# Graph layer: edge-network messages summed per node, then normalised

A Trainium2 kernel in raw Bass, and a series of changes to it. Each change is traced through the code, then its result is given.

Edges are taken in 208 groups of 512, spread over five chunks. For each group TensorE, ScalarE and VectorE build edge weights in `ps_w` (W1, softplus, W2), a one-hot of `dst` ids gathers node rows into `ps_x`, and `multiply` writes the products to `msg`, whose rows are scattered into the DRAM tensor `messages` at `row_idx`. There each chunk is sorted into 49 blocks of 128 `src` nodes; two buffers alternate between chunks, and zeros are filled from `least` upward in each block for chunks 0 and 1 only. `load_region` reads whole blocks back and `sum_block` adds their rows per node with a one-hot of lane numbers, which carry `c * P` so that an earlier chunk's rows never match; counted semaphores order each hand-over, and `general_path` runs when `flag` is set. With the check's 6250 nodes chunk 0 has 258 tiles (33,024 rows), chunks 1 and 2 have 259 each, and `buffer_rows` is 33,152.

## The inputs

The reference program's inputs, by name, type and shape:

~~~text
x: float32 [6250, 128]
src: int32 [106250]
dst: int32 [106250]
edge_attr_128: float32 [106250, 128]
L0_gnn_W1: float32 [128, 128]
L0_gnn_b1: float32 [128]
L0_gnn_W2: float32 [128, 128]
L0_gnn_b2: float32 [128]
~~~

## The kernel

This version passes the check below. Parts that the changes do not touch are left out, as marked.

~~~python
import math
from contextlib import ExitStack
from itertools import groupby
import numpy as np
import concourse.bass as bass
from concourse import mybir
P = 128
TILES = 4
GROUP = P * TILES
DEPTH = 4
ROUND = 4
COLS = ROUND * TILES
LN2 = math.log(2.0)
EPS = 1e-5
SPLITS = 3
BLOCKS = 49
KINDS = BLOCKS + 1
WIDTH = P + 4
CHUNKS = (52, 52, 52, 36, 16)
SIGMAS = 5.5
DRIFT = 60
FILL_ROWS = 12
ENGINES = 16
BUFFERS = 2
ITEM_TILES = 6
ITEM_BLOCKS = 4
REGIONS = 4
HOTS = 4
def gnn_program(nc, x, src, dst, edge, w1, b1, w2, b2, out):
    fp32, bf16 = mybir.dt.float32, mybir.dt.bfloat16
    i32, u16, u8 = mybir.dt.int32, mybir.dt.uint16, mybir.dt.uint8
    ALU, ACT, AX = mybir.AluOpType, mybir.ActivationFunctionType, mybir.AxisListType
    nodes, feat = x.shape
    edges = edge.shape[0]
    assert feat == P and -(-nodes // P) == BLOCKS
    groups = -(-edges // GROUP)
    whole = edges // GROUP
    assert groups == whole + 1 and sum(CHUNKS) == groups
    last_start = edges - GROUP
    repeated = whole * GROUP - last_start
    max_base = nodes - P
    late_groups = groups - P
    tail = nodes - P * (BLOCKS - 1)
    rounds = groups // ROUND
# ... lines 45 to 47 left out
    def first_group(c):
        return sum(CHUNKS[:c])
    def chunk_of(g):
        return next(c for c in range(chunk_n) if g < first_group(c + 1))
    def loops(c, b, margin):
        n0, n1 = (first_group(h) * GROUP * nodes / edges for h in (c, c + 1))
        low = max(b * P, n0 - margin if c else 0)
        return max(0, min((b + 1) * P, nodes, n1 + margin) - low)
    def share(c, b):
        n = CHUNKS[c] * GROUP - (repeated if c == chunk_n - 1 else 0)
        return n * (edges - nodes) / edges * min(P, nodes - b * P) / nodes
    def tiles_of(c, b):
        if b == BLOCKS:
            return 2 if c == chunk_n - 1 else 0
        mean = share(c, 0)
        most = mean + SIGMAS * math.sqrt(mean) + loops(c, min(b, BLOCKS - 2), DRIFT)
        return math.ceil(most / P)
    def cap(c, b):
        return P * tiles_of(c, b)
    def least(c, b):
        mean = share(c, b)
        low = max(0, mean - SIGMAS * math.sqrt(mean) + loops(c, b, -DRIFT))
        return cap(c, b) - math.ceil((cap(c, b) - low) / FILL_ROWS) * FILL_ROWS
    def extra(c):
        n = [tiles_of(c, b) for b in range(BLOCKS)]
        more = [b for b in range(BLOCKS) if n[b] > min(n)]
        assert max(n) == min(n) + 1 and more == list(range(more[0], more[0] + len(more)))
        return min(n), more[0], len(more)
    def rows_of(c):
        return sum(cap(c, b) for b in range(KINDS))
    buffer_rows = max(rows_of(c) for c in range(chunk_n))
    def chunk_row(c):
        return c % BUFFERS * buffer_rows
    def block_row(c, b):
        return chunk_row(c) + sum(cap(c, a) for a in range(b))
    sorted_rows = BUFFERS * buffer_rows + max(CHUNKS) * GROUP
    items = []
    for c in range(chunk_n):
        for k, same in groupby(range(BLOCKS), lambda b: tiles_of(c, b)):
            same = list(same)
            n = min(ITEM_TILES // k, ITEM_BLOCKS)
            items += [(c, b, min(n, same[-1] + 1 - b), k) for b in same[::n]]
    first_item = [next(i for i, item in enumerate(items) if item[0] == c) for c in range(chunk_n)]
    first_item.append(len(items))
    ctx = ExitStack()
    with ctx:
        def sb(name, shape, dtype):
            return ctx.enter_context(nc.sbuf_tensor(name, shape, dtype))
        def bank(name):
            return ctx.enter_context(nc.psum_tensor(name, [P, GROUP], fp32))
        def sem(name):
            return ctx.enter_context(nc.semaphore(name))
        def sems(name, n):
            return [sem(f"{name}{k}") for k in range(n)]
        messages = nc.dram_tensor("messages", (sorted_rows, WIDTH), fp32, kind="Internal").ap()
        dst_ids = nc.dram_tensor("dst_ids", (groups, GROUP), u8, kind="Internal").ap()
        dst_full = nc.dram_tensor("dst_full", (groups, GROUP), u16, kind="Internal").ap()
        src_ids = nc.dram_tensor("src_ids", (groups, GROUP), u16, kind="Internal").ap()
        spare = -(-(BLOCKS * P + 1 + P - nodes) // FILL_ROWS)
        table_rows = nodes + spare * FILL_ROWS
        table = nc.dram_tensor("table", (table_rows, feat), fp32, kind="Internal").ap()
        ident = sb("ident", [P, P], fp32)
# ... lines 110 to 116 left out
        lane_row = sb("lane_row", [P, chunk_n * P], fp32)
        kind_row = sb("kind_row", [P, KINDS], bf16)
        zeros = sb("zeros", [P, FILL_ROWS * WIDTH], fp32)
        w1_sb = sb("w1_sb", [P, P], fp32)
        w2_sb = sb("w2_sb", [P, P], fp32)
# ... lines 122 to 129 left out
        id_n = (P, late_groups)
        id_in = [sb(f"id_in{k}", [n, 2, GROUP], i32) for k, n in enumerate(id_n)]
        id_out = [sb(f"id_out{k}", [n, GROUP], u8) for k, n in enumerate(id_n)]
        src_f = [sb(f"src_f{k}", [n, GROUP], fp32) for k, n in enumerate(id_n)]
        repeated_ids = sb("repeated_ids", [1, repeated], i32)
        lo = sb("lo", [P, 2], fp32)
        hi = sb("hi", [P, 2], fp32)
        base_f = sb("base_f", [P, 2], fp32)
        base_diag = sb("base_diag", [P, groups], fp32)
        span = sb("span", [P, 2], fp32)
# ... lines 140 to 149 left out
        lane_of = sb("lane_of", [P, groups * TILES], fp32)
        kind_hot = sb("kind_hot", [P, 2, max_cols * KINDS], bf16)
        by8 = sb("by8", [P, max_rounds, 8, KINDS], bf16)
        counts = sb("counts", [P, 2, max_rounds, KINDS], bf16)
        counts_so_far = sb("counts_so_far", [P, 2, max_rounds, KINDS], bf16)
        equal = sb("equal", [P, 2, max_rounds, COLS], bf16)
        earlier = sb("earlier", [P, max_rounds, COLS], bf16)
        offset = sb("offset", [P, 2, max_cols], fp32)
        chosen = sb("chosen", [P, COLS, KINDS], fp32)
        rank_sum = sb("rank_sum", [P, 2, COLS], fp32)
        row_idx = sb("row_idx", [P, groups * TILES], i32)
# ... lines 161 to 163 left out
        window_x = sb("window_x", [P, DEPTH, feat], fp32)
        onehot = sb("onehot", [P, 2, GROUP], fp32)
        softlog = sb("softlog", [P, 2, GROUP], fp32)
        soft = sb("soft", [P, 2, GROUP], fp32)
# ... lines 168 to 291 left out
            begin = first_group(c + 1) + 8
            stretch = CHUNKS[c + 1] - (9 if c < chunk_n - 2 else 2)
            item_step += [begin + i * stretch // n for i in range(n)]
        items_at = {s: [i for i in range(loop_items) if item_step[i] == s]
                    for s in range(steps + 8)}
        assert all(sum(items[i][2] for i in mine) <= ITEM_BLOCKS and len(mine) <= min(HOTS, REGIONS)
                   for mine in items_at.values())
        last_step = max(steps, max(item_step) + 2)
        last_n = items[-1][2]
        out_stores = len(items) - loop_items + (last_n > 1)
        def slot(g):
            return g % DEPTH, g // DEPTH
        def scattered_by(g):
            return [16 * TILES * ((g - b) // DEPTH + 1) for b in range(DEPTH)]
        def columns(c):
            return slice(first_group(c) * TILES, first_group(c + 1) * TILES)
        def hot_view(c):
            n = CHUNKS[c] * TILES
            return kind_hot[:, c % 2, 0:KINDS * n].rearrange("p (n b) -> p n b", b=KINDS)
        def out_views(b0, n):
            return out[b0 * P:(b0 + n) * P, :].rearrange("(b l) f -> l b f", l=P)
        def fills(c, rows_at_once):
            found = []
            for (low, high), same in groupby(range(BLOCKS), lambda b: (least(c, b), cap(c, b))):
                same = list(same)
                for b in same[::ENGINES]:
                    n = min(ENGINES, same[-1] + 1 - b)
                    place = messages[block_row(c, b):block_row(c, b + n), :].rearrange(
                        "(b r) w -> b r w", b=n)
                    step = rows_at_once if n > 1 else high - low
                    for r0 in range(low, high, step):
                        r1 = min(high, r0 + step)
                        found.append((
                            place[:, r0:r1, :].rearrange("b (m r) w -> b m (r w)", r=FILL_ROWS),
                            zeros[0:n, :].unsqueeze(1).broadcast_to(
                                [n, (r1 - r0) // FILL_ROWS, FILL_ROWS * WIDTH])))
            r0, r1 = chunk_row(c) + rows_of(c), chunk_row(c) + buffer_rows
            if r1 > r0:
                r = (r1 - r0) // 32
                assert r <= FILL_ROWS
                found.append((messages[r0:r1, :].rearrange("(p r) w -> p (r w)", p=32),
                              zeros[0:32, 0:r * WIDTH]))
            return found
        fills_of = [fills(c, FILL_ROWS * (4 if c else 100)) for c in range(BUFFERS)]
        def lane_parts(k):
            j0, j1 = k * P * TILES, (k * P + id_n[k]) * TILES
            both = [(c, slice(max(j0, columns(c).start), min(j1, columns(c).stop))) for c in range(chunk_n)]
            return [(c, part) for c, part in both if part.start < part.stop]
        def region_view(i):
            c, b, n, k = items[i]
            return messages[block_row(c, b):block_row(c, b + n), :].rearrange(
                "(b p k) w -> p b (k w)", b=n, p=P)
        def region_tile(i):
            c, b, n, k = items[i]
            return region[:, i % REGIONS, 0:n * k, :].rearrange("p (b k) w -> p b (k w)", b=n)
        def last_bank(i):
            return (ps_y, ps_t, ps_h[0], ps_h[1])[(i - loop_items) % 4]
        def counted_at(c):
            return first_group(c) // ROUND + 2
        def ranks_until(r):
            return r + sum(counted_at(c) < r for c in range(chunk_n))
        PIECES = 8
        piece_at = {}
        for c in range(chunk_n - 1):
            every = max(1, (CHUNKS[c] - 12) // PIECES)
            for j in range(PIECES):
                piece_at[first_group(c) + 4 + j * every] = (c + 1, j)
        @block.sync
        def _(sp):
            ids = (dst, src)
            def load_ids(k, j, arrived):
                if k == 0:
                    sp.dma_start(id_in[0][:, j, :], ids[j][0:P * GROUP].rearrange("(p e) -> p e", p=P)
                                 ).then_inc(arrived, 16)
                    return
                for p0, n in ((0, 64), (64, late_groups - 65)):
                    e0 = (P + p0) * GROUP
                    sp.dma_start(id_in[1][p0:p0 + n, j, :],
                                 ids[j][e0:e0 + n * GROUP].rearrange("(p e) -> p e", p=n)
                                 ).then_inc(arrived, 16)
                last = id_in[1][late_groups - 1:late_groups, j, :]
                if j == 0:
                    sp.dma_start(last, dst[last_start:edges].rearrange("(p e) -> p e", p=1)
                                 ).then_inc(arrived, 16)
                else:
                    sp.wait_ge(repeated_set, 1)
                    sp.dma_start(last[:, 0:repeated], repeated_ids[:, :]).then_inc(arrived, 16)
                    sp.dma_start(last[:, repeated:GROUP],
                                 src[last_start + repeated:edges].rearrange("(p e) -> p e", p=1)
                                 ).then_inc(arrived, 16)
            def save_ids(k):
                sp.wait_ge(ids_ready, k + 1)
                sp.dma_start(dst_ids[k * P:k * P + id_n[k], :], id_out[k][:, :]).then_inc(ids_saved, 16)
            def load_edges(g):
                b, rnd = slot(g)
                if g >= DEPTH:
                    sp.wait_ge(transposed, g - DEPTH + 1)
                start = last_start if g == whole else g * GROUP
                sp.dma_start(edge_sb[:, b, :, :].rearrange("p q f -> p (q f)"),
                             edge[start:start + GROUP, :].rearrange("(p q) f -> p (q f)", q=TILES)
                             ).then_inc(edge_in[b], 16)
            def load_rows(g):
                b, rnd = slot(g)
                if g >= DEPTH:
                    sp.wait_ge(onehot_ready, g - DEPTH + 1)
                if g in (0, P):
                    sp.wait_ge(ids_saved, 16 * (g // P + 1))
                sp.dma_start(id_rows[:, b, :],
                             dst_ids[g:g + 1, :].broadcast_to([P, GROUP])).then_inc(rows_in[b], 16)
            def load_window(g):
                b, rnd = slot(g)
                if g in (0, P):
                    sp.wait_ge(base_ready, g // P + 1)
                base = sp.value_load(base_row[0:1, g:g + 1], min_val=0, max_val=max_base)
                if g >= DEPTH:
                    sp.wait_ge(x_summed, g - DEPTH + 1)
                sp.dma_start(window_x[:, b, :], x[bass.ds(base, P), :]).then_inc(window_in[b], 16)
            def load_region(i):
                c = items[i][0]
                if i == first_item[c]:
                    for d, n in enumerate(scattered_by(first_group(c + 1) - 1)):
                        sp.wait_ge(scattered[d], n)
                if i >= REGIONS:
                    sp.wait_ge(y_summed, i - REGIONS + 1)
                sp.dma_start(region_tile(i), region_view(i)).then_inc(region_in[i % REGIONS], 16)
# ... lines 417 to 436 left out
            for s in range(last_step):
# ... lines 438 to 452 left out
                if s >= 4 and todo:
                    c, place, zero = todo.pop(0)
                    sp.dma_start(place, zero).then_inc(prefilled[c], 16)
            assert not todo
            for i in range(loop_items, len(items)):
# ... lines 458 to 480 left out
            def general_path():
# ... lines 482 to 485 left out
                sp.dma_start(table[nodes:table_rows, :].rearrange("(p r) f -> p (r f)", r=FILL_ROWS),
                             zeros[0:spare, 0:FILL_ROWS * feat]).then_inc(g_table_set, 16)
                sp.wait_ge(g_ids_saved, 64)
                general(0)
# ... lines 490 to 505 left out
        def _(pool):
# ... lines 507 to 509 left out
            for place, zero in fills_of[0]:
                pool.dma_start(place, zero).then_inc(prefilled[0], 16)
            pool.memset(ident[:, :], 0.0).then_inc(pool_const, 1)
            pool.memset(lower[:, :], 1.0).then_inc(pool_const, 1)
# ... lines 514 to 566 left out
            def general_path():
                pool.drain().then_inc(g_arrived, 1)
                pool.wait_ge(g_arrived, 5)
                pool.wait_ge(g_table_set, 32)
                general(0)
                with pool.Fori(1, whole) as g:
                    general(g)
                general(whole)
# ... lines 575 to 578 left out
        def _(act):
            nc.scalar.preload_act_table_set("natural_log_exp_and_others")
            def convert_src(k):
                act.wait_ge(src_in[k], (16, 64)[k])
                nc.scalar.activation(src_f[k][:, :], id_in[k][:, 1, :], ACT.Copy
                                     ).then_inc(src_ready, 1)
            convert_src(0)
            def copy_edge_t(g):
                act.wait_ge(transposed, g + 1)
                if g >= 2:
                    act.wait_ge(h_ready, g - 1)
                nc.scalar.activation(edge_t[:, g % 2, :], ps_t[:, :], ACT.Copy).then_inc(edge_t_ready, 1)
# ... lines 591 to 603 left out
            def copy_x_dst(g):
                act.wait_ge(x_summed, g + 1)
                if g >= 2:
                    act.wait_ge(msg_ready, g - 1)
                nc.scalar.activation(x_dst[:, g % 2, :], ps_x[:, :], ACT.Copy).then_inc(x_dst_ready, 1)
            def put_lanes(g):
                b, rnd = slot(g)
                if g == 0:
                    act.wait_ge(lanes_ready, len(lane_parts(0)))
                if g == P:
                    act.wait_ge(lanes_ready, len(lane_parts(0)) + len(lane_parts(1)))
                if g >= DEPTH:
                    act.wait_ge(scattered[b], 16 * TILES * rnd)
                nc.scalar.activation(msg[:, b, :, P:P + 1],
                                     lane_of[:, g * TILES:(g + 1) * TILES].unsqueeze(2), ACT.Copy
                                     ).then_inc(lane_put, 1)
# ... lines 620 to 639 left out
            def general(g):
                act.wait_ge(g_transposed, g + 1)
                nc.scalar.activation(edge_t[:, 0, :], ps_t[:, :], ACT.Copy).then_inc(g_edge_t, 1)
                act.wait_ge(g_h, g + 1)
                part = softlog[:, 0, :]
                nc.scalar.activation(part, ps_h[0][:, :], ACT.Abs, bias=b1_col[:, 0:1]).then_inc(g_abs, 1)
                act.wait_ge(g_abs, g + 1)
                nc.scalar.activation(part, part, ACT.Exp, scale=-1.0).then_inc(g_exp, 1)
                act.wait_ge(g_exp, g + 1)
                nc.scalar.activation(part, part, ACT.Ln, bias=one[:, 0:1]).then_inc(g_log, 1)
                act.wait_ge(g_comb, g + 1)
                nc.scalar.activation(soft[:, 1, :], ps_x[:, :], ACT.Copy).then_inc(g_summed, 1)
            def general_path():
                act.drain().then_inc(g_arrived, 1)
                act.wait_ge(g_arrived, 5)
                for n, (j, k) in enumerate(((0, 0), (0, 1), (1, 0), (1, 1))):
                    if n:
                        act.wait_ge(g_ids_saved, 16 * n)
                    nc.scalar.activation(id_words[0:id_n[k], :], id_in[k][:, j, :], ACT.Copy
                                         ).then_inc(g_ids_ready, 1)
                    act.wait_ge(g_ids_ready, n + 1)
# ... lines 661 to 675 left out
        def _(dve):
            done = [0]
            def then(ins):
                done[0] += 1
                ins.then_inc(prep, 1)
                dve.wait_ge(prep, done[0])
# ... lines 682 to 687 left out
            nc.vector.memset(over[:, :, :], 0.0).then_inc(dve_const, 1)
            nc.vector.memset(base_diag[:, :], 0.0).then_inc(dve_const, 1)
            nc.vector.memset(y_sb[:, BLOCKS - 1, :], 0.0).then_inc(dve_const, 1)
            dve.wait_ge(dve_const, 9)
            for row, of, n_chunks in ((most_row, cap, chunk_n), (least_row, least, BUFFERS)):
                for c in range(n_chunks):
                    for n, same in groupby(range(BLOCKS), lambda b: of(c, b)):
                        same = list(same)
                        done[0] += 1
                        nc.vector.memset(row[:, c, same[0]:same[-1] + 1], float(n)).then_inc(prep, 1)
            def find_base(k):
                n, g0 = id_n[k], k * P
                dve.wait_ge(dst_in[k], (16, 48)[k])
                then(nc.vector.tensor_reduce(lo[0:n, k:k + 1], id_in[k][:, 0, :], AX.X, ALU.min))
                then(nc.vector.tensor_reduce(hi[0:n, k:k + 1], id_in[k][:, 0, :], AX.X, ALU.max))
                then(nc.vector.tensor_scalar(base_f[:, k:k + 1], lo[:, k:k + 1], float(max_base), None,
                                             ALU.min))
                if k == 0:
                    dve.wait_ge(pool_const, 9)
                nc.vector.tensor_scalar(base_diag[0:n, g0:g0 + n], ident[0:n, 0:n],
                                        base_f[0:n, k:k + 1], None, ALU.mult).then_inc(diag_ready, 1)
                nc.vector.tensor_scalar(id_out[k][:, :], id_in[k][:, 0, :], base_f[0:n, k:k + 1], 255.0,
                                        ALU.subtract, ALU.min).then_inc(ids_ready, 1)
                dve.wait_ge(base_sum, k + 1)
                into = (ps_x, ps_y)[k]
                nc.vector.tensor_copy(base_row[:, g0:g0 + n], into[0:1, 0:n]).then_inc(base_ready, 1)
            def find_outside():
                then(nc.vector.tensor_tensor(span[:, :], hi[:, :], base_f[:, :], ALU.subtract))
                then(nc.vector.tensor_scalar(outside[:, :], span[:, :], float(P - 1), None, ALU.is_gt))
                nc.vector.tensor_reduce(outside_any[:, :], outside[:, :], AX.X, ALU.max
                                        ).then_inc(outside_ready, 1)
            def turn_src(k):
                n = id_n[k]
                cols = slice(k * P * TILES, (k * P + n) * TILES)
                dve.wait_ge(src_turned, k + 1)
                turned = (ps_w[0], ps_y)[k][:, :].rearrange("p (q g) -> p g q", q=TILES)[:, 0:n, :]
                then(nc.vector.tensor_copy(
                    node_i[:, cols].rearrange("p (g q) -> p g q", q=TILES), turned))
                then(nc.vector.tensor_scalar(row_idx[:, cols], node_i[:, cols], 7, None,
                                             ALU.arith_shift_right))
                then(nc.vector.tensor_copy(block_of[:, cols], row_idx[:, cols]))
                then(nc.vector.tensor_scalar(node_i[:, cols], node_i[:, cols], P - 1, None,
                                             ALU.bitwise_and))
                for c, part in lane_parts(k):
                    nc.vector.tensor_scalar(lane_of[:, part], node_i[:, part], float(c * P), None, ALU.add
                                            ).then_inc(lanes_ready, 1)
            def prepare(c, j):
                n = CHUNKS[c] * TILES
                r = n // COLS
                hots, kinds = hot_view(c), block_of[:, columns(c)]
                if j < 4:
                    j0, j1 = j * n // 4, (j + 1) * n // 4
                    nc.vector.tensor_tensor(
                        hots[:, j0:j1, :], kinds[:, j0:j1].unsqueeze(2).broadcast_to([P, j1 - j0, KINDS]),
                        kind_row[:, :].unsqueeze(1).broadcast_to([P, j1 - j0, KINDS]), ALU.is_equal
                    ).then_inc(prep, 1)
                    done[0] += 1
# ... lines 745 to 757 left out
                    for k in range(1, r):
                        then(nc.vector.tensor_tensor(
                            counts_so_far[:, c % 2, k, :], counts_so_far[:, c % 2, k - 1, :],
                            counts[:, c % 2, k - 1, :], ALU.add))
                else:
                    by_round = kinds.rearrange("p (r c) -> p r c", c=COLS)
                    if j == 6:
                        then(nc.vector.memset(earlier[:, 0:r, :], 0.0))
                    for d in (range(1, 8) if j == 6 else range(8, COLS)):
                        same = equal[:, d % 2, 0:r, d:COLS]
                        then(nc.vector.tensor_tensor(same, by_round[:, :, d:COLS],
                                                     by_round[:, :, 0:COLS - d], ALU.is_equal))
                        then(nc.vector.tensor_tensor(earlier[:, 0:r, d:COLS], earlier[:, 0:r, d:COLS],
                                                     same, ALU.add))
                    if j == 7:
                        k, b0, m = extra(c)
                        into = offset[:, c % 2, 0:n]
                        then(nc.vector.tensor_scalar(into, kinds, float(b0), 0.0, ALU.subtract, ALU.max))
                        then(nc.vector.tensor_scalar(into, into, float(m), float(P), ALU.min, ALU.mult))
                        then(nc.vector.tensor_tensor(into, into, earlier[:, 0:r, :].rearrange(
                            "p r c -> p (r c)"), ALU.add))
                        nc.vector.scalar_tensor_tensor(into, kinds, float(P * k), into,
                                                       ALU.mult, ALU.add).then_inc(chunk_ready, 1)
                        dve.wait_ge(chunk_ready, c + 1)
            def choose(r):
                c = chunk_of(r * ROUND)
                k = r - first_group(c) // ROUND
                dve.wait_ge(rank_ready, ranks_until(r) + 1)
                hots = hot_view(c)[:, k * COLS:(k + 1) * COLS, :]
                nc.vector.tensor_tensor(
                    chosen[:, :, :], ps_r[:, 0:KINDS].unsqueeze(1).broadcast_to([P, COLS, KINDS]),
                    hots, ALU.mult).then_inc(rank_taken, 1)
            def sum_chosen(r):
                c = chunk_of(r * ROUND)
                dve.wait_ge(rank_taken, ranks_until(r) + 1)
                nc.vector.tensor_reduce(rank_sum[:, r % 2, :], chosen[:, :, :], AX.X, ALU.add
                                        ).then_inc(rank_summed, 1)
            def place(r):
                c = chunk_of(r * ROUND)
                k = r - first_group(c) // ROUND
                dve.wait_ge(rank_summed, r + 1)
                nc.vector.scalar_tensor_tensor(
                    row_idx[:, r * COLS:(r + 1) * COLS], rank_sum[:, r % 2, :], float(chunk_row(c)),
                    offset[:, c % 2, k * COLS:(k + 1) * COLS], ALU.add, ALU.add
                ).then_inc(row_idx_ready, 1)
            def check_counts(c):
                dve.wait_ge(rank_ready, ranks_until(counted_at(c)) + 2)
                total = ps_r[0:1, 0:BLOCKS]
                if c < BUFFERS:
                    then(nc.vector.tensor_tensor(over[:, c, BLOCKS:2 * BLOCKS], total,
                                                 least_row[:, c, :], ALU.is_lt))
                nc.vector.tensor_tensor(over[:, c, 0:BLOCKS], total, most_row[:, c, :], ALU.is_gt
                                        ).then_inc(rank_taken, 1)
# ... lines 811 to 832 left out
            def make_onehot(g):
                b, rnd = slot(g)
                dve.wait_ge(rows_in[b], 16 * (rnd + 1))
                if g >= 2:
                    dve.wait_ge(x_summed, g - 1)
                nc.vector.tensor_scalar(onehot[:, g % 2, :], id_rows[:, b, :], lane[:, 0:1],
                                        None, ALU.is_equal).then_inc(onehot_ready, 1)
            def softplus(g):
                dve.wait_ge(log_ready, g + 1)
                if g >= 2:
                    dve.wait_ge(w_ready, g - 1)
                nc.vector.scalar_tensor_tensor(soft[:, g % 2, :], ps_h[g % 2][:, :], b1_neg[:, 0:1],
                                               softlog[:, g % 2, :], ALU.max, ALU.add
                                               ).then_inc(soft_ready, 1)
            def multiply(g):
                b, rnd = slot(g)
                dve.wait_ge(w_ready, g + 1)
                dve.wait_ge(x_dst_ready, g + 1)
                if g >= DEPTH:
                    dve.wait_ge(scattered[b], 16 * TILES * rnd)
                nc.vector.tensor_tensor(msg[:, b, :, 0:P],
                                        ps_w[g % 2][:, :].rearrange("p (q f) -> p q f", q=TILES),
                                        x_dst[:, g % 2, :].rearrange("p (q f) -> p q f", q=TILES),
                                        ALU.mult).then_inc(msg_ready, 1)
            def make_hot(i):
                c, _, n, k = items[i]
                dve.wait_ge(region_in[i % REGIONS], 16 * (i // REGIONS + 1))
                if i >= HOTS:
                    dve.wait_ge(y_summed, i - HOTS + 1)
                lanes = lane_row[:, c * P:(c + 1) * P].unsqueeze(1).broadcast_to([P, n * k, P])
                nc.vector.tensor_tensor(
                    hot[:, i % HOTS, 0:n * k, :], lanes,
                    region[:, i % REGIONS, 0:n * k, P:P + 1].broadcast_to([P, n * k, P]), ALU.is_equal
                ).then_inc(hot_ready, 1)
            def add_y(mine, sums):
                c, b = items[mine[0]][0:2]
                n = sum(items[i][2] for i in mine)
                if mine[0] == 0:
                    dve.wait_ge(x_in, 32)
                if c:
                    dve.wait_ge(y_added, first_item[c])
                dve.wait_ge(y_summed, mine[-1] + 1)
                rows = y_sb[:, b:b + n, :].rearrange("p b f -> p (b f)")
                nc.vector.tensor_tensor(rows, sums[:, 0:n * feat], rows, ALU.add
                                        ).then_inc(y_added, len(mine))
# ... lines 878 to 910 left out
            def statistics(i):
                _, b, n, _ = items[i]
                add_y([i], last_bank(i))
                dve.wait_ge(y_added, i + 1)
                for a in range(b, b + n):
                    nc.vector.bn_stats(stats[:, a, :], y_sb[:, a, :]).then_inc(stats_ready, 1)
            def aggregate(i):
                _, b, n, _ = items[i]
                dve.wait_ge(stats_ready, b + n)
                for a in range(b, b + n):
                    nc.vector.bn_aggr(mean_var[:, a, :], stats[:, a, :]).then_inc(mean_var_ready, 1)
            def scales(i):
                _, b, n, _ = items[i]
                dve.wait_ge(std_ready, b + n)
                nc.vector.reciprocal(rstd[:, b:b + n], std[:, b:b + n]).then_inc(rstd_ready, n)
                dve.wait_ge(rstd_ready, b + n)
                nc.vector.scalar_tensor_tensor(shift[:, b:b + n], mean_var[:, b:b + n, 0], -1.0,
                                               rstd[:, b:b + n], ALU.mult, ALU.mult
                                               ).then_inc(shift_ready, n)
# ... lines 930 to 969 left out
            def general_path():
                nc.vector.drain().then_inc(g_arrived, 1)
                dve.wait_ge(g_arrived, 5)
                then(nc.vector.tensor_scalar(trash_col[:, :], lane[:, :], float(BLOCKS * P + 1), None,
                                             ALU.add))
                general(0)
# ... lines 976 to 991 left out
            with dve.If(dve.value_load(flag[0:1, 0:1], min_val=0, max_val=1) == 1):
                general_path()
        @block.tensor
        def _(pe):
            def sum_base(k):
                n, g0 = id_n[k], k * P
                pe.wait_ge(diag_ready, k + 1)
                into = (ps_x, ps_y)[k]
                nc.tensor.matmul(into[:, 0:n], ones_f[0:n, :], base_diag[0:n, g0:g0 + n],
                                 start=True, stop=True).then_inc(base_sum, 1)
            def turn_src(k):
                n = id_n[k]
                into = (ps_w[0], ps_y)[k]
                pe.wait_ge(src_ready, k + 1)
                if k == 1:
                    pe.wait_ge(base_ready, 2)
                for q in range(TILES):
                    last = nc.tensor.transpose(into[:, q * P:q * P + n], src_f[k][:, q::TILES],
                                               ident[0:n, 0:n])
                last.then_inc(src_turned, 1)
            def transpose(g):
                b, rnd = slot(g)
                pe.wait_ge(edge_in[b], 16 * (rnd + 1))
                if g >= 1:
                    pe.wait_ge(edge_t_ready, g)
                for q in range(TILES):
                    last = nc.tensor.transpose(ps_t[:, q * P:(q + 1) * P], edge_sb[:, b, q, :],
                                               ident[:, :])
                last.then_inc(transposed, 1)
            def layer1(g):
                pe.wait_ge(edge_t_ready, g + 1)
                if g >= 2:
                    pe.wait_ge(soft_ready, g - 1)
                nc.tensor.matmul(ps_h[g % 2][:, :], w1_sb[:, :], edge_t[:, g % 2, :],
                                 start=True, stop=True).then_inc(h_ready, 1)
            def sum_x(g):
                b, rnd = slot(g)
                pe.wait_ge(window_in[b], 16 * (rnd + 1))
                pe.wait_ge(onehot_ready, g + 1)
                if g >= 1:
                    pe.wait_ge(x_dst_ready, g)
                for q in range(TILES):
                    last = nc.tensor.matmul(ps_x[:, q * P:(q + 1) * P], onehot[:, g % 2, q::TILES],
                                            window_x[:, b, :], start=True, stop=True)
                last.then_inc(x_summed, 1)
            def layer2(g):
                if g >= 2:
                    pe.wait_ge(msg_ready, g - 1)
                if g == 0:
                    pe.wait_ge(b2_ready, TILES)
                nc.tensor.matmul(ps_w[g % 2][:, :], ones[:, :],
                                 b2_rows[:, :, :].rearrange("p q f -> p (q f)"),
                                 start=True, stop=False, skip_group_check=True)
                pe.wait_ge(soft_ready, g + 1)
                for q in range(TILES):
                    last = nc.tensor.matmul(ps_w[g % 2][:, q * P:(q + 1) * P],
                                            soft[:, g % 2, q * P:(q + 1) * P], w2_sb[:, :],
                                            start=False, stop=True, skip_group_check=True)
                last.then_inc(w_ready, 1)
            def rank(r):
                c = chunk_of(r * ROUND)
                k = r - first_group(c) // ROUND
                if k == 0:
                    pe.wait_ge(chunk_ready, c + 1)
                if r:
                    pe.wait_ge(rank_taken, ranks_until(r))
                nc.tensor.matmul(ps_r[:, 0:KINDS], strict[:, :], counts[:, c % 2, k, :],
                                 start=True, stop=False)
                nc.tensor.matmul(ps_r[:, 0:KINDS], ones[:, :], counts_so_far[:, c % 2, k, :],
                                 start=False, stop=True).then_inc(rank_ready, 1)
            def count_chunk(c):
                k = CHUNKS[c] // ROUND - 1
                pe.wait_ge(rank_taken, ranks_until(counted_at(c)) + 1)
                nc.tensor.matmul(ps_r[:, 0:KINDS], ones[:, :], counts[:, c % 2, k, :],
                                 start=True, stop=False)
                nc.tensor.matmul(ps_r[:, 0:KINDS], ones[:, :], counts_so_far[:, c % 2, k, :],
                                 start=False, stop=True).then_inc(rank_ready, 1)
            def sum_block(i, into):
                _, _, n, tiles = items[i]
                pe.wait_ge(hot_ready, i + 1)
                for a in range(n):
                    for k in range(tiles):
                        last = nc.tensor.matmul(into[:, a * feat:(a + 1) * feat],
                                                hot[:, i % HOTS, a * tiles + k, :],
                                                region[:, i % REGIONS, a * tiles + k, 0:feat],
                                                start=(k == 0), stop=(k == tiles - 1))
                last.then_inc(y_summed, 1)
            def sum_blocks(mine):
                if mine and mine[0]:
                    pe.wait_ge(y_added, mine[0])
                a = 0
                for i in mine:
                    n = items[i][2]
                    sum_block(i, ps_y[:, a * feat:(a + n) * feat])
                    a += n
            def sum_last(i):
                if i == loop_items:
                    pe.wait_ge(edge_t_ready, groups)
                    pe.wait_ge(soft_ready, groups)
                pe.wait_ge(y_added, max(loop_items, i - 3))
                sum_block(i, last_bank(i)[:, :])
# ... lines 1093 to 1097 left out
            pe.wait_ge(b1_ready, 1)
            nc.tensor.matmul(ps_w[1][:, 0:P], b1_rows[:, :], w2_sb[:, :], start=True, stop=True
                             ).then_inc(b2_shift, 1)
            rank(0)
# ... lines 1102 to 1122 left out
            pe.wait_ge(rank_taken, rounds + chunk_n)
            nc.tensor.matmul(ps_r[0:1, 0:1], outside_any[:, :], ones_f[:, 0:1], start=True, stop=True
                             ).then_inc(outside_sum, 1)
            def general(g):
                pe.wait_ge(g_edge_in, 16 * (g + 1))
                for q in range(TILES):
                    last = nc.tensor.transpose(ps_t[:, q * P:(q + 1) * P], edge_sb[:, 0, q, :],
                                               ident[:, :])
                last.then_inc(g_transposed, 1)
                pe.wait_ge(g_edge_t, g + 1)
                nc.tensor.matmul(ps_h[0][:, :], w1_sb[:, :], edge_t[:, 0, :],
                                 start=True, stop=True).then_inc(g_h, 1)
                nc.tensor.matmul(ps_w[0][:, :], ones[:, :],
# ... lines 1136 to 1138 left out
                for q in range(TILES):
                    last = nc.tensor.matmul(ps_w[0][:, q * P:(q + 1) * P],
                                            soft[:, 0, q * P:(q + 1) * P], w2_sb[:, :],
                                            start=False, stop=True, skip_group_check=True)
                last.then_inc(g_w, 1)
                pe.wait_ge(g_msg, g + 1)
                pe.wait_ge(g_add_idx, g + 1)
                for q in range(TILES):
                    last = nc.tensor.matmul(ps_x[:, q * P:(q + 1) * P], softlog[:, 1, q * P:(q + 1) * P],
                                            edge_t[:, 1, q * P:(q + 1) * P], start=True, stop=True)
                last.then_inc(g_comb, 1)
            def general_path():
                pe.drain().then_inc(g_arrived, 1)
                pe.wait_ge(g_arrived, 5)
                general(0)
                with pe.Fori(1, whole) as g:
                    general(g)
                general(whole)
# ... lines 1157 to 1159 left out
_INPUTS = ["x", "src", "dst", "edge_attr_128", "L0_gnn_W1", "L0_gnn_b1", "L0_gnn_W2", "L0_gnn_b2"]
def kernel(**inputs):
# ... lines 1162 to 1165 left out
    for name in _INPUTS:
        a = np.ascontiguousarray(inputs[name])
        arrays[f"in_{name}"] = a
        views.append(nc.dram_tensor(f"in_{name}", a.shape, mybir.dt.from_np(a.dtype),
                                    kind="ExternalInput").ap())
    shape = np.asarray(inputs["x"]).shape
    views.append(nc.dram_tensor("out", shape, mybir.dt.float32, kind="ExternalOutput").ap())
# ... lines 1173 to 1175 left out
~~~

## The check

Each version is built for the chip and then run in the instruction-level simulator with its race detector on. The run must end, and the outputs must be finite and agree with the reference within bounds. A version can fail by a data race (a PSUM bank conflict among them), a semaphore race, a deadlock, NaN or inf, wrong values, a read of memory that it has not written, or a refusal by the build. The simulator fills memory that was never written with NaN and refuses most reads of bytes that still belong to an earlier tile.

## Change 1, to the kernel above

~~~diff
--- before.py
+++ after.py
@@ -706,7 +706,9 @@
                     dve.wait_ge(pool_const, 9)
                 nc.vector.tensor_scalar(base_diag[0:n, g0:g0 + n], ident[0:n, 0:n],
                                         base_f[0:n, k:k + 1], None, ALU.mult).then_inc(diag_ready, 1)
-                nc.vector.tensor_scalar(id_out[k][:, :], id_in[k][:, 0, :], base_f[0:n, k:k + 1], 255.0,
+                nc.vector.tensor_scalar(id_out[k][:, :].rearrange("n (q p) -> n p q", q=TILES),
+                                        id_in[k][:, 0, :].rearrange("n (p q) -> n p q", q=TILES),
+                                        base_f[0:n, k:k + 1], 255.0,
                                         ALU.subtract, ALU.min).then_inc(ids_ready, 1)
                 dve.wait_ge(base_sum, k + 1)
                 into = (ps_x, ps_y)[k]
@@ -1031,7 +1033,7 @@
                 if g >= 1:
                     pe.wait_ge(x_dst_ready, g)
                 for q in range(TILES):
-                    last = nc.tensor.matmul(ps_x[:, q * P:(q + 1) * P], onehot[:, g % 2, q::TILES],
+                    last = nc.tensor.matmul(ps_x[:, q * P:(q + 1) * P], onehot[:, g % 2, q * P:(q + 1) * P],
                                             window_x[:, b, :], start=True, stop=True)
                 last.then_inc(x_summed, 1)
             def layer2(g):
~~~

The change writes `id_out` with each group's destination ids regrouped from `(p q)` to `(q p)` order, and `sum_x` now takes contiguous slices of `onehot`. Two things are to be checked: whether slice `q` of `onehot` gives `ps_x` the same edge on each partition as slice `q` of `ps_w`, and whether every reader of `id_out`, `dst_ids` and `id_rows` expects the new order.

`load_edges` puts edge `4p + q` of a group on partition `p`, slot `q` of `edge_sb`, and `transpose` sends slot `q` to columns `q * P:(q + 1) * P` of `ps_t`. `layer2` takes the same columns of `soft` as stationary operand, so row `p` of slice `q` in `ps_w` is edge `4p + q`. The new output view `"n (q p) -> n p q"` stores input element `4p + q` at position `128q + p`. Row `p` of slice `q` in `ps_x` comes from `onehot` column `128q + p`, the same edge, for all 512 pairs that `multiply` forms.

`save_ids` copies `id_out` to `dst_ids` row by row, `load_rows` broadcasts one row into `id_rows`, and `make_onehot` compares it column by column, so the new order reaches `sum_x` intact. One instruction writes all 512 positions once and still increments `ids_ready`. The scatter's lanes come from `src_f[k][:, q::TILES]`, filled from the untouched `id_in`, and put edge `4p + q` on partition `p` too.

Verdict: it passes the check.

Result: the version passed the check.

## Change 2, to the kernel above

~~~diff
--- before.py
+++ after.py
@@ -20,6 +20,7 @@
 SIGMAS = 5.5
 DRIFT = 60
 FILL_ROWS = 12
+GAP = 2
 ENGINES = 16
 BUFFERS = 2
 ITEM_TILES = 6
@@ -67,7 +68,8 @@
     def least(c, b):
         mean = share(c, b)
         low = max(0, mean - SIGMAS * math.sqrt(mean) + loops(c, b, -DRIFT))
-        return cap(c, b) - math.ceil((cap(c, b) - low) / FILL_ROWS) * FILL_ROWS
+        high = cap(c, b) + GAP
+        return high - math.ceil((high - low) / FILL_ROWS) * FILL_ROWS
     def extra(c):
         n = [tiles_of(c, b) for b in range(BLOCKS)]
         more = [b for b in range(BLOCKS) if n[b] > min(n)]
@@ -79,7 +81,7 @@
     def chunk_row(c):
         return c % BUFFERS * buffer_rows
     def block_row(c, b):
-        return chunk_row(c) + sum(cap(c, a) for a in range(b))
+        return chunk_row(c) + sum(cap(c, a) + GAP for a in range(b))
     sorted_rows = BUFFERS * buffer_rows + max(CHUNKS) * GROUP
     items = []
     for c in range(chunk_n):
@@ -310,14 +312,16 @@
             return kind_hot[:, c % 2, 0:KINDS * n].rearrange("p (n b) -> p n b", b=KINDS)
         def out_views(b0, n):
             return out[b0 * P:(b0 + n) * P, :].rearrange("(b l) f -> l b f", l=P)
+        def places(c, b, n):
+            return messages[block_row(c, b):block_row(c, b + n), :].rearrange(
+                "(b r) w -> b r w", b=n)
         def fills(c, rows_at_once):
             found = []
-            for (low, high), same in groupby(range(BLOCKS), lambda b: (least(c, b), cap(c, b))):
+            for (low, high), same in groupby(range(BLOCKS), lambda b: (least(c, b), cap(c, b) + GAP)):
                 same = list(same)
                 for b in same[::ENGINES]:
                     n = min(ENGINES, same[-1] + 1 - b)
-                    place = messages[block_row(c, b):block_row(c, b + n), :].rearrange(
-                        "(b r) w -> b r w", b=n)
+                    place = places(c, b, n)
                     step = rows_at_once if n > 1 else high - low
                     for r0 in range(low, high, step):
                         r1 = min(high, r0 + step)
@@ -339,8 +343,7 @@
             return [(c, part) for c, part in both if part.start < part.stop]
         def region_view(i):
             c, b, n, k = items[i]
-            return messages[block_row(c, b):block_row(c, b + n), :].rearrange(
-                "(b p k) w -> p b (k w)", b=n, p=P)
+            return places(c, b, n)[:, 0:cap(c, b), :].rearrange("b (p k) w -> p b (k w)", p=P)
         def region_tile(i):
             c, b, n, k = items[i]
             return region[:, i % REGIONS, 0:n * k, :].rearrange("p (b k) w -> p b (k w)", b=n)
@@ -776,7 +779,7 @@
                         then(nc.vector.tensor_scalar(into, into, float(m), float(P), ALU.min, ALU.mult))
                         then(nc.vector.tensor_tensor(into, into, earlier[:, 0:r, :].rearrange(
                             "p r c -> p (r c)"), ALU.add))
-                        nc.vector.scalar_tensor_tensor(into, kinds, float(P * k), into,
+                        nc.vector.scalar_tensor_tensor(into, kinds, float(P * k + GAP), into,
                                                        ALU.mult, ALU.add).then_inc(chunk_ready, 1)
                         dve.wait_ge(chunk_ready, c + 1)
             def choose(r):
~~~

The change puts `GAP` rows after each block in `messages`, in `block_row`, `least`, the fills, the region views and `offset`, and leaves `rows_of` as it was. Two things are to be checked: whether the row `place` computes from `offset` lies in the block that `block_row` names, and whether `buffer_rows`, taken from `rows_of`, keeps the two buffers and the closing fill clear of each other's blocks.

`prepare` forms `kinds` times `P * k + GAP`, plus `P` for each wider block passed, and `place` adds the rank. Block `b` then starts at the caps before it plus `2b`, which is the sum in `block_row`. Each message lies in the block named.

`rows_of` still sums caps alone, 33,024 for chunk 0. `block_row(0, 48)` is 33,024 - 640 + 96 = 32,480, and that block's fill runs from its row `least` up to its row 642, to 33,122. The closing fill starts at `chunk_row(c) + rows_of(c)` = 33,024, so both write rows 33,024 to 33,121. Pool's loop over `fills_of[0]` issues them with no wait between; the Trainium skill, in "DMA: Bandwidth & Descriptors", gives no write order between two DMAs of one queue.

Both write zeros, so this pair alone would not harm a chip, but it is a data race. A second fault comes later: block 48 of chunk 2 ends at 33,250, past `buffer_rows` = 33,152 and inside block 0 of chunk 1. The fills stand near the top of Pool's program and clash first.

Verdict: it fails with a data race.

Result: the version failed with a data race.

~~~text
RaceCondition: Single-core race (core 0)
WRITE(messages) without proper synchronization with prior op WRITE(messages) that updates prefilled0 to 112, but this WRITE only waited on prefilled0 >= 0. Both are SDMA packets (numbered per (queue, engine) ring, over the whole run, in the order their producers registered them): prior is packets on SWDGE queue 0 (qPoolDynamic) engines 0,1,2,3,4,5,6,7,8,9,10,11,12,13,14,15 (#6 on engine 0); current is packets on SWDGE queue 0 (qPoolDynamic) engines 0,1,2,3,4,5,6,7,8,9,10,11,12,13,14,15 (#7 on engine 0): the two DMAs spray these bytes over their engines differently (or the simulator does not kn [cut]
[cut]
~~~

## Change 3, to the kernel above

~~~diff
--- before.py
+++ after.py
@@ -20,6 +20,7 @@
 SIGMAS = 5.5
 DRIFT = 60
 FILL_ROWS = 12
+GAP = 2
 ENGINES = 16
 BUFFERS = 2
 ITEM_TILES = 6
@@ -67,19 +68,20 @@
     def least(c, b):
         mean = share(c, b)
         low = max(0, mean - SIGMAS * math.sqrt(mean) + loops(c, b, -DRIFT))
-        return cap(c, b) - math.ceil((cap(c, b) - low) / FILL_ROWS) * FILL_ROWS
+        high = cap(c, b) + GAP
+        return high - math.ceil((high - low) / FILL_ROWS) * FILL_ROWS
     def extra(c):
         n = [tiles_of(c, b) for b in range(BLOCKS)]
         more = [b for b in range(BLOCKS) if n[b] > min(n)]
         assert max(n) == min(n) + 1 and more == list(range(more[0], more[0] + len(more)))
         return min(n), more[0], len(more)
     def rows_of(c):
-        return sum(cap(c, b) for b in range(KINDS))
+        return sum(cap(c, b) + GAP for b in range(KINDS))
     buffer_rows = max(rows_of(c) for c in range(chunk_n))
     def chunk_row(c):
         return c % BUFFERS * buffer_rows
     def block_row(c, b):
-        return chunk_row(c) + sum(cap(c, a) for a in range(b))
+        return chunk_row(c) + sum(cap(c, a) + GAP for a in range(b))
     sorted_rows = BUFFERS * buffer_rows + max(CHUNKS) * GROUP
     items = []
     for c in range(chunk_n):
@@ -310,14 +312,16 @@
             return kind_hot[:, c % 2, 0:KINDS * n].rearrange("p (n b) -> p n b", b=KINDS)
         def out_views(b0, n):
             return out[b0 * P:(b0 + n) * P, :].rearrange("(b l) f -> l b f", l=P)
+        def places(c, b, n):
+            return messages[block_row(c, b):block_row(c, b + n), :].rearrange(
+                "(b r) w -> b r w", b=n)
         def fills(c, rows_at_once):
             found = []
-            for (low, high), same in groupby(range(BLOCKS), lambda b: (least(c, b), cap(c, b))):
+            for (low, high), same in groupby(range(BLOCKS), lambda b: (least(c, b), cap(c, b) + GAP)):
                 same = list(same)
                 for b in same[::ENGINES]:
                     n = min(ENGINES, same[-1] + 1 - b)
-                    place = messages[block_row(c, b):block_row(c, b + n), :].rearrange(
-                        "(b r) w -> b r w", b=n)
+                    place = places(c, b, n)
                     step = rows_at_once if n > 1 else high - low
                     for r0 in range(low, high, step):
                         r1 = min(high, r0 + step)
@@ -339,8 +343,7 @@
             return [(c, part) for c, part in both if part.start < part.stop]
         def region_view(i):
             c, b, n, k = items[i]
-            return messages[block_row(c, b):block_row(c, b + n), :].rearrange(
-                "(b p k) w -> p b (k w)", b=n, p=P)
+            return places(c, b, n)[:, 0:cap(c, b), :].rearrange("b (p k) w -> p b (k w)", p=P)
         def region_tile(i):
             c, b, n, k = items[i]
             return region[:, i % REGIONS, 0:n * k, :].rearrange("p (b k) w -> p b (k w)", b=n)
@@ -776,7 +779,7 @@
                         then(nc.vector.tensor_scalar(into, into, float(m), float(P), ALU.min, ALU.mult))
                         then(nc.vector.tensor_tensor(into, into, earlier[:, 0:r, :].rearrange(
                             "p r c -> p (r c)"), ALU.add))
-                        nc.vector.scalar_tensor_tensor(into, kinds, float(P * k), into,
+                        nc.vector.scalar_tensor_tensor(into, kinds, float(P * k + GAP), into,
                                                        ALU.mult, ALU.add).then_inc(chunk_ready, 1)
                         dve.wait_ge(chunk_ready, c + 1)
             def choose(r):
~~~

The change puts `GAP` rows after each block in `messages`, counts them in `rows_of` for all `KINDS`, and adds `GAP` to the block stride in `offset`. Two things are to be checked: whether the row from `offset` lies in the block that `block_row` names, and whether every row between the last block's fill and the closing fill is written before any later chunk sharing the buffer reads it.

`prepare` multiplies `kinds` by `float(P * k + GAP)` and adds `P` per wider block passed, so block `b` starts at the caps before it plus `2b`. `block_row` sums `cap(c, a) + GAP` over the same blocks. The two rows agree.

`rows_of` adds `GAP` for all 50 kinds, 100 rows, while the 49 blocks carry 98. Block 48 of chunk 0 starts at 33,024 - 640 + 96 = 32,480, and its fill ends at 32,480 + 642 = 33,122. The closing fill begins at `chunk_row(c) + rows_of(c)` = 33,124. Rows 33,122 and 33,123 get no zeros, and `fills_of` holds lists for chunks 0 and 1 only.

Chunk 2 takes buffer 0 again. Its block 48 starts at 33,152 - 640 + 96 = 32,608, so the two rows are its rows 514 and 515, inside the 640 that `region_view` takes. Its `share` is 425 with deviation 20.6 and its self-loops end at block 37, so row 514 lies over four deviations past the expected end of its messages. `load_region` reads two rows never written, which hold NaN.

Verdict: it produces NaN or inf.

Result: the version produced NaN or inf.

~~~text
NonfiniteError: messages has 264 nan elements, 0.3125%
~~~

## Change 4, to the kernel above

~~~diff
--- before.py
+++ after.py
@@ -1031,7 +1031,7 @@
                 if g >= 1:
                     pe.wait_ge(x_dst_ready, g)
                 for q in range(TILES):
-                    last = nc.tensor.matmul(ps_x[:, q * P:(q + 1) * P], onehot[:, g % 2, q::TILES],
+                    last = nc.tensor.matmul(ps_x[:, q * P:(q + 1) * P], onehot[:, g % 2, q * P:(q + 1) * P],
                                             window_x[:, b, :], start=True, stop=True)
                 last.then_inc(x_summed, 1)
             def layer2(g):
~~~

The change makes `sum_x` take contiguous slices of `P` columns of `onehot` where it took every `TILES`-th column, and leaves `id_out` as it was. Two things are to be checked: whether the four slices cover each column of `onehot` once, and whether row `p` of slice `q` in `ps_x` belongs to the same edge as row `p` of slice `q` in `ps_w`, which `multiply` pairs.

The slices `q * P:(q + 1) * P` for `q` from 0 to 3 are 0 to 127, 128 to 255, 256 to 383 and 384 to 511. They cover the 512 columns of `onehot` once each, so `ps_x` is written in full and no wait or count moves.

`find_base` writes `id_out` in the order of `id_in`, so column `j` of `id_rows` and of `onehot` is edge `j`. By the Trainium skill's page "TensorE: Matmul & The Clock Gate" a matmul gives `lhsT.T @ rhs`, so row `p` of slice `q` in `ps_x` is the node row for edge `128q + p`. On the other side `load_edges` reads `"(p q) f -> p (q f)"`, so `edge_sb[:, b, q, :]` holds edge `4p + q` on partition `p`, and `transpose` and `layer2` keep it there in `ps_w`.

`128q + p` equals `4p + q` only where `127q = 3p`: at `p = 0, q = 0` and `p = 127, q = 3`. For row 1 of slice 0, `multiply` pairs the weights of edge 4 with the node of edge 1. In all, 510 of 512 messages per group mix two edges.

Verdict: it gives wrong values.

Result: the version gave wrong values.

~~~text
output 0 (6250, 128): relative error 1.259e+00 (under 2e-2 is asked for); farthest at (2667, 46): 3.5414137840270996 for -3.754136085510254
~~~

## Change 5, on top of change 1

~~~diff
--- before.py
+++ after.py
@@ -1033,7 +1033,7 @@
                 if g >= 1:
                     pe.wait_ge(x_dst_ready, g)
                 for q in range(TILES):
-                    last = nc.tensor.matmul(ps_x[:, q * P:(q + 1) * P], onehot[:, g % 2, q * P:(q + 1) * P],
+                    last = nc.tensor.matmul(ps_x[:, q * P:(q + 1) * P], onehot[:, g % 2, q::TILES],
                                             window_x[:, b, :], start=True, stop=True)
                 last.then_inc(x_summed, 1)
             def layer2(g):
~~~

The change makes `sum_x` take every `TILES`-th column of `onehot` again, while `find_base` still writes `id_out` in `(q p)` order. Two things are to be checked: whether the columns that slice `q` selects hold the edges whose messages `multiply` takes from slice `q` of `ps_w`, and whether the four strided slices together cover each column of `onehot` once.

In the version it starts from, `id_out` position `128q + p` holds the id of edge `4p + q`, and `save_ids`, `load_rows` and `make_onehot` carry that order into the columns of `onehot`. The slice `q::TILES` takes column `4p + q` for row `p`. That column lies in run `p // 32` at place `(4p + q) % 128`, so it holds edge `4 * ((4p + q) % 128) + p // 32`. `load_edges`, `transpose` and `layer2` leave edge `4p + q` in row `p` of slice `q` of `ps_w`. The two agree only where `q = p // 32` and `3p = 127q`, at `p = 0, q = 0` and `p = 127, q = 3`. For row 1 of slice 0, column 4 is edge 16, and `multiply` pairs its node with the weights of edge 4.

The strided slices take columns 0, 4, 8 and so on, then 1, 5, 9, and cover all 512 once, so `ps_x` is written in full and every semaphore count stands. The run completes, with 510 of 512 messages in each group built from two different edges.

Verdict: it gives wrong values.

Result: the version gave wrong values.

~~~text
output 0 (6250, 128): relative error 1.258e+00 (under 2e-2 is asked for); farthest at (3348, 48): 4.044747352600098 for -4.0847930908203125
~~~
